# A change to a kernel

A Trainium2 kernel in raw Bass. Each change is traced through the code before it is run; then its result is given, and at the end why.

## The inputs

From the reference program:

~~~python
kernel_name = 'mk_adj_preln_d2_adj_r2_20bb8a'
~~~

The reference program's inputs, by name, type and shape:

~~~text
x: float32 [8, 1024, 128]
adj: float32 [1024, 1024]
L0_gnn_Ws: float32 [3, 128, 128]
L0_gnn_bias: float32 [128]
L1_gnn_weight_1: float32 [128, 128, 7]
~~~

## The kernel

This version passes the check below. Parts that the changes do not touch are left out, as marked.

~~~python
from contextlib import ExitStack
import concourse.bass as bass
from concourse import mybir
F32 = mybir.dt.float32
F16 = mybir.dt.float16
BF16 = mybir.dt.bfloat16
I32 = mybir.dt.int32
ALU = mybir.AluOpType
ACT = mybir.ActivationFunctionType
AX = mybir.AxisListType
ABSMAX = bass.bass_isa.ReduceOp.absmax
P = 128
EXPONENT = 0x7F800000
TINY = 2.0 ** -100
PART = 2.0 ** 14
H_SCALE = 2.0 ** 11
EPS = 1e-5
def build(nc, x, adj_t, w0, bias, w1, out):
    T2, _, HC = x.shape
    M = T2 // 2
    N = M * P
    F = bias.shape[0]
    HB = HC // F
    NB = [3, 4]
    DIAG = N + P
    J1 = 2 * M
    LOADS = M // 2
    BOUND = PART / (F * 2)
    adj_pairs = adj_t.rearrange("(i k p) m -> i p k m", p=P, k=2)
    x_pairs = x.rearrange("(i k) p n -> i p k n", k=2)
    with ExitStack() as ctx:
        def sb(name, shape, dt=F32):
            return ctx.enter_context(nc.sbuf_tensor(name, shape, dt))
        def sem(name):
            return ctx.enter_context(nc.semaphore(name))
        G = sb("G", [P, 3, 2 * M, HC])
        work = sb("work", [P, 4 * N])
        stage = [work[:, h * 2 * N:(h + 1) * 2 * N].rearrange("p (k m) -> p k m", k=2) for h in range(2)]
# ... lines 39 to 42 left out
        ATh_all = sb("ATh", [P, M * DIAG], F16)
        ATl_all = sb("ATl", [P, M * DIAG], F16)
        ATh, ATl = (t[:, 0:M * N].rearrange("p (k m) -> p k m", k=M) for t in (ATh_all, ATl_all))
        ATh_diag, ATl_diag = (t[:, :].rearrange("p (k m) -> p k m", m=DIAG)[:, :, 0:P]
                              for t in (ATh_all, ATl_all))
        ADh = sb("ADh", [P, M, P], F16)
        ADl = sb("ADl", [P, M, P], F16)
# ... lines 50 to 52 left out
        w0_in = sb("w0_in", [P, 3, F])
# ... lines 54 to 58 left out
        offdiag = sb("offdiag", [P, P], F16)
        bias_b = sb("bias_b", [P, F])
        deg_sb = Zl[1][0:1, 0:2 * N // HC, :].rearrange("p m n -> p (m n)").bitcast(F32)
# ... lines 62 to 69 left out
        asum = [sb(f"asum{h}", [P, 2]) for h in range(2)]
        ascale = [sb(f"ascale{h}", [P, 2]) for h in range(2)]
# ... lines 72 to 92 left out
        pw = sb("pw", [P, 16, 6])
        psA = ctx.enter_context(nc.psum_tensor("psA", [P, 2, 512], F32))
        psT = ctx.enter_context(nc.psum_tensor("psT", [P, 2, 512], F32))
        psW = ctx.enter_context(nc.psum_tensor("psW", [P, HB, 512], F32))
        deg_row = [psA[0:1, v, :] for v in range(2)]
# ... lines 98 to 105 left out
        S = {n: sem(n) for n in names}
# ... lines 107 to 112 left out
        def tile(j, t):
            return G[:, j, t, :]
        def by_batch(ap):
            return ap.rearrange("p (b f) -> p b f", f=F)
        def two_batches(ap, e):
            return by_batch(ap)[:, 2 * e:2 * e + 2, :]
        TARGET = [1, 0, 2, 1, 0]
        SOURCE = {0: 2, 2: 1, 3: 1, 6: 2, 7: 2, 8: 1, 9: 1}
        SPLIT_NO = {0: 0, 2: 1, 3: 2, 6: 3, 7: 4, 8: 5, 9: 6}
        block = ctx.enter_context(nc.Block())
        @block.sync
        def _(sp):
            sp.dma_start(w0_in[:, :, :], w0.rearrange("k i o -> i k o")).then_inc(w_in0, 16)
            def load_x(i):
                if i >= 2:
                    sp.wait_ge(x_in[i % 2], 16 * (i // 2))
                sp.dma_start(G[:, 0, 2 * i:2 * i + 2, :], x_pairs[i]).then_inc(x_in[i % 2], 16)
            def load_adj(i):
                if i >= 2:
                    sp.wait_ge(at_lo, 2 * (i - 1))
                sp.dma_start(stage[i % 2], adj_pairs[i]).then_inc(adj_in[i % 2], 16)
            load_x(0)
            load_adj(0)
            sp.dma_start(bias_b[:, :], bias.partition_broadcast(P)).then_inc(bias_in, 16)
            load_x(1)
            load_adj(1)
            load_x(2)
            for i in range(2, LOADS):
                load_x(i + 1)
                load_adj(i)
            for i in range(LOADS + 1, 2 * LOADS):
                load_x(i)
            sp.dma_start(w1_in[:, :, :], w1.rearrange("k i o -> i k o")).then_inc(w_in1, 16)
            with sp.Fori(0, 2 * M) as t:
                sp.wait_ge(bank_free, t + 8 * M + 3)
                sp.dma_start(out[t], tile(0, t)).then_inc(out_done, 16)
            sp.wait_ge(out_done, 16 * 2 * M)
        @block.gpsimd
        def _(pool):
            nc.gpsimd.memset(ident[:, :], 0.0).then_inc(consts, 1)
            nc.gpsimd.memset(offdiag[:, :], 1.0).then_inc(consts, 1)
            nc.gpsimd.memset(one[:, :], 1.0).then_inc(consts, 1)
            pool.wait_ge(consts, 3)
            for t, v in ((ident, 1.0), (offdiag, 0.0)):
                nc.gpsimd.affine_select(out=t[:, :], in_=t[:, :], compare_op=ALU.not_equal, fill=v, base=0,
                                        pattern=[[-1, P]], channel_multiplier=1).then_inc(consts, 1)
            pool.wait_ge(w_max, 1)
            nc.gpsimd.partition_all_reduce(wgmax[:, 0:1], wmax[:, 0:1], P, ABSMAX).then_inc(w_gmax, 1)
            pool.wait_ge(consts, 5)
            pool.wait_ge(bias_in, 16)
            def add_bias(t):
                pool.wait_ge(xn_done, t + 1)
                pool.nop(nofuse=True)
                nc.gpsimd.tensor_tensor(by_batch(tile(0, t)), by_batch(tile(0, t)),
                                        bias_b[:, :].unsqueeze(1).broadcast_to([P, HB, F]), ALU.add).then_inc(bias_added, 1)
            with pool.Fori(0, LOADS) as i:
                add_bias(2 * i)
                add_bias(2 * i + 1)
                for v in range(2):
                    k = 2 * i + v
                    for at, ad, ready in ((ATh_diag, ADh, at_hi), (ATl_diag, ADl, at_lo)):
                        pool.wait_ge(ready, k + 1)
                        nc.gpsimd.tensor_copy(ad[:, k, :], at[:, k, :]).then_inc(ad_copied, 1)
                    pool.wait_ge(ad_copied, 2 * k + 2)
                    pool.nop(nofuse=True)
                    for at in (ATh_diag, ATl_diag):
                        last = nc.gpsimd.tensor_tensor(at[:, k, :], at[:, k, :], offdiag[:, :], ALU.mult)
                    last.then_inc(at_masked, 1)
            for v in range(2):
                add_bias(M + v)
            pool.wait_ge(f_max, 1)
            for i in range(2):
                nc.gpsimd.partition_all_reduce(fgmax[:, i:i + 1], fmax[:, i:i + 1], P, ABSMAX).then_inc(f_gmax, 1)
            with pool.Fori(M + 2, 2 * M) as t:
                add_bias(t)
            pool.wait_ge(w_max, 2)
            nc.gpsimd.partition_all_reduce(wgmax[:, 1:2], wmax[:, 1:2], P, ABSMAX).then_inc(w_gmax, 1)
            for n, q in enumerate(q for q in SPLIT_NO if q):
                pool.wait_ge(half_max, n + 1)
                c = q % 2
                nc.gpsimd.partition_all_reduce(hgmax[:, c:c + 1], hmax[:, c:c + 1], P, ABSMAX).then_inc(half_gmax, 1)
        @block.scalar
        def _(act):
            def deviation(call, v):
                act.wait_ge(ln_var, call + 1)
                nc.scalar.activation(sd[:, v, :], var[:, v, :], ACT.Sqrt).then_inc(ln_sd, 1)
            def normalise(tiles):
                for t, u in tiles:
                    for b in range(HB):
                        last = nc.scalar.activation(xn[u][:, b * F:(b + 1) * F], tile(0, t)[:, b * F:(b + 1) * F],
                                                    ACT.Identity, scale=rstd[:, u, b:b + 1], bias=shift[:, u, b:b + 1])
                    last.then_inc(xn_done, 1)
            def transposed_hi(j, u):
                act.wait_ge(xT_done, j + 1)
                nc.scalar.activation(hTh[u][:, :], psT[:, u, :], ACT.Relu).then_inc(hT_hi, 1)
            def columns(j, t, layer, z=None, m=None, halves=(0, 1)):
                k = NB[layer] - 1
                addends = slice(F, (k if z is not None else k + 1) * F)
                for e in halves:
                    act.wait_ge(hw_done, 2 * j + e + 1)
                    if z is not None:
                        nc.scalar.activation(two_batches(Zh[z][:, m, :], e), psW[:, 2 * e:2 * e + 2, k * F:(k + 1) * F],
                                             ACT.Copy, scale=zw[:, layer, bass.ds(m, 1)])
                    ps = psW[:, 2 * e:2 * e + 2, addends].rearrange("p b (k f) -> p k b f", f=F)
                    to = G[:, 1:1 + ps.shape[1], t, 2 * e * F:2 * (e + 1) * F].rearrange("p k (b f) -> p k b f", f=F)
                    nc.scalar.activation(to, ps, ACT.Copy, scale=wback[:, layer:layer + 1]).then_inc(cols_done, 1)
            def weights_hi(layer):
                act.wait_ge(w_scale, layer + 1)
                nc.scalar.activation(Wh[layer][:, :], wcat[layer][:, 0:NB[layer], :].rearrange("p k o -> p (k o)"),
                                     ACT.Copy, scale=wscale[:, layer:layer + 1]).then_inc(w_hi, 1)
            def split_hi_tile(q, m):
                c = q % 2
                scale = zscale0[:, :] if q == 0 else zscale[:, c, :]
                nc.scalar.activation(Zh[q % 3][:, m, :], tile(SOURCE[q], m + c * M), ACT.Copy,
                                     scale=scale[:, bass.ds(m, 1)]).then_inc(z_hi, 1)
            def split_hi(q):
                act.wait_ge(scale_ready, SPLIT_NO[q] + 1)
                if q == 0:
                    for m in range(M):
                        split_hi_tile(q, m)
                else:
                    with act.Fori(0, M) as m:
                        split_hi_tile(q, m)
            def column_sums(r):
                act.wait_ge(adj_in[r % 2], 16 * (r // 2 + 1))
                for v in range(2):
                    last = nc.scalar.activation(junk[v], stage[r % 2][:, v, :], ACT.Abs, accum_out=asum[r % 2][:, v:v + 1])
                last.then_inc(a_sum, 1)
            def adjacency_hi(r):
                act.wait_ge(a_scale, r + 1)
                for v in range(2):
                    nc.scalar.activation(ATh[:, 2 * r + v, :], stage[r % 2][:, v, :], ACT.Copy,
                                         scale=ascale[r % 2][:, v:v + 1]).then_inc(at_hi, 1)
            deviation(0, slice(0, 2))
            column_sums(0)
            act.wait_ge(ln_shift, 1)
            normalise([(0, 0)])
            weights_hi(0)
            normalise([(1, 1)])
            deviation(1, slice(0, 2))
            for r in range(2 * LOADS + 1):
                def finish(v):
                    if r:
                        z, m = (1, 2 * (r - 1) + v - M) if r > LOADS else (None, None)
                        columns(2 * (r - 1) + v, 2 * (r - 1) + v, 0, z, m)
                def transposed(v):
                    if r < 2 * LOADS:
                        transposed_hi(2 * r + v, v)
                def normalise_next(v):
                    if r < 2 * LOADS - 1:
                        if v == 0:
                            act.wait_ge(ln_shift, r + 2)
                        normalise([(2 * (r + 1) + v, v)])
                finish(0)
                transposed(0)
                if r == 0:
                    transposed(1)
                    adjacency_hi(0)
                normalise_next(0)
                if r == LOADS:
                    act.wait_ge(degrees, LOADS)
                    nc.scalar.copy(deg_sb[0:1, 512:2 * 512], deg_row[1]).then_inc(deg_copied, 1)
                finish(1)
                if r:
                    transposed(1)
                if r == LOADS:
                    act.wait_ge(dinv_step, 1)
                    nc.scalar.activation(root[:, :], root_in[:, :], ACT.Sqrt).then_inc(dinv_step, 1)
                normalise_next(1)
                if r < 2 * LOADS - 2:
                    deviation(r + 2, slice(0, 2))
                if 0 < r < LOADS:
                    adjacency_hi(r)
                if r < LOADS - 1:
                    column_sums(r + 1)
                if r == LOADS:
                    split_hi(0)
                    act.wait_ge(f_scaled, 1)
            weights_hi(1)
            split_hi(2)
            def follow(c, m, u, last=False):
                j = m - 1 + J1 + c * M
                finished = (j, m - 1 + c * M, 1, (4 + c) % 3, m - 1)
                transposed_hi(j, 1 - u)
                deviation(j + 1 - J1 + 2 * LOADS, u)
                columns(*finished, halves=(0,))
                act.wait_ge(ln_shift, j + 1 - J1 + 2 * LOADS + 1)
                normalise([(m + c * M, u)])
                if c == 1 and last:
# ... lines 302 to 328 left out
                split_hi(q)
        @block.tensor
        def _(pe):
            def products(q, m, bank, ks, arriving=False, first=0, final=M - 1):
                zh, zl = Zh[q % 3], Zl[q % 3]
                for k in ks:
                    if arriving:
                        pe.wait_ge(z_lo, k + 1)
                    for a, z in ((ATh, zh), (ATh, zl), (ATl, zh)):
                        last = nc.tensor.matmul(psA[:, bank, :], a[:, k, bass.ts(m, P)], z[:, k, :],
                                                start=(k == first and z is zh and a is ATh),
                                                stop=(k == final and a is ATl))
                if ks[-1] == final:
                    last.then_inc(mm_done, 1)
            def chain_transpose(j, u):
                pe.wait_ge(xn_done, j + 1)
                pe.wait_ge(hT_lo, j + 1)
                for b in range(HB):
                    last = nc.tensor.transpose(psT[:, u, b * F:(b + 1) * F], xn[u][:, b * F:(b + 1) * F], ident[:, :])
                last.then_inc(xT_done, 1)
            def chain_weights(j, u, layer, halves=(0, 1)):
                pe.wait_ge(hT_hi, j + 1)
                n = NB[layer] * F
                for e in halves:
                    pe.wait_ge(psW_free, 2 * j + e + 1)
                    for b in (2 * e, 2 * e + 1):
                        for w in (Wh, Wl):
                            nc.tensor.matmul(psW[:, b, 0:n], hTh[u][:, b * F:(b + 1) * F], w[layer][:, :],
                                             start=(w is Wh), stop=False)
                    pe.wait_ge(hT_lo, j + 3)
                    for b in (2 * e, 2 * e + 1):
                        last = nc.tensor.matmul(psW[:, b, 0:n], hTl[u][:, b * F:(b + 1) * F], Wh[layer][:, :],
                                                start=False, stop=True)
                    last.then_inc(hw_done, 1)
            def slot(q, m, bank):
                pe.wait_ge(bank_free, m + q * M + 1)
                products(q, m, bank, range(M))
            def slot_with_chain(q, m, bank, j, u, last_tile=None):
                pe.wait_ge(bank_free, m + q * M + 1)
                products(q, m, bank, range(M - 2))
                chain_transpose(j, u)
                products(q, m, bank, range(M - 2, M - 1))
                if last_tile is not None:
                    pe.wait_ge(z_lo, last_tile)
                products(q, m, bank, range(M - 1, M))
                chain_weights(j, u, 1)
            pe.wait_ge(consts, 5)
            def pair_transpose(r):
                for v in range(2):
                    chain_transpose(2 * r + v, v)
            def pair_degrees(r):
                for k in (2 * r, 2 * r + 1):
                    pe.wait_ge(at_masked, k + 1)
                    for a in (ATh, ATl):
                        for n in range(2):
                            last = nc.tensor.matmul(deg_row[n], abackb[:, k:k + 1], a[:, k, n * 512:(n + 1) * 512],
                                                    start=(k == 0 and a is ATh), stop=(k == M - 1 and a is ATl))
                last.then_inc(degrees, 1)
            for r in range(LOADS):
                pair_transpose(r)
                if r:
                    chain_weights(2 * r - 1, 1, 0)
                else:
                    pe.wait_ge(w_lo, 1)
                chain_weights(2 * r, 0, 0)
                if r:
                    pair_degrees(r - 1)
            pair_transpose(LOADS)
            chain_weights(M - 1, 1, 0, halves=(0,))
            pair_degrees(LOADS - 1)
            chain_weights(M - 1, 1, 0, halves=(1,))
            pe.wait_ge(deg_copied, 2)
            for m in range(M):
                last = nc.tensor.matmul(deg_ps[:, m:m + 1], deg_sb[0:1, m * P:(m + 1) * P], one[0:1, :], start=True, stop=True)
            last.then_inc(deg_ready, 1)
            chain_weights(M, 0, 0)
            pair_transpose(LOADS + 1)
            pe.wait_ge(deg_read, 3)
            pe.wait_ge(bank_free, 1)
            products(0, 0, 0, range(M), arriving=True)
            for s in range(1, LOADS + 1):
                r = LOADS + s
                if 1 < s < LOADS:
                    pair_transpose(r)
                pe.wait_ge(bank_free, s + 1)
                products(0, s, s % 2, range(M // 2))
                chain_weights(2 * r - 1, 1, 0)
                products(0, s, s % 2, range(M // 2, M))
                if s < LOADS:
                    chain_weights(2 * r, 0, 0)
            for m in range(LOADS + 1, M):
                slot(0, m, m % 2)
            pe.wait_ge(zc_lo, 2 * M)
            with pe.Fori(0, LOADS) as i:
                for u in range(2):
                    slot(1, 2 * i + u, u)
            pe.wait_ge(w_lo, 2)
            for c in range(2):
                q = 2 + c
                z_all = M * (SPLIT_NO[q] + 1)
                if c == 0:
                    pe.wait_ge(z_lo, z_all)
                    slot(q, 0, 0)
                    slot(q, 1, 1)
                    chain_transpose(J1, 0)
                    pe.wait_ge(bank_free, 2 + q * M + 1)
                    products(q, 2, 0, range(2))
                    chain_weights(J1, 0, 1)
# ... lines 437 to 440 left out
                else:
                    pe.wait_ge(z_lo, z_all - 1)
                    slot_with_chain(q, 0, 0, J1 + M - 1, 1, last_tile=z_all)
                    slot_with_chain(q, 1, 1, J1 + M, 0)
# ... lines 445 to 447 left out
                        m = 2 * i + (1 if u else 2)
                        slot_with_chain(q, m, u, m - 1 + J1 + c * M, 1 - u)
                slot_with_chain(q, M - 1, 1, M - 2 + J1 + c * M, 0)
            pe.wait_ge(zc_lo, 4 * M)
            pe.wait_ge(bank_free, 4 * M + 1)
            products(4, 0, 0, range(1, M - 1), first=1, final=0)
            chain_transpose(J1 + 2 * M - 1, 1)
# ... lines 455 to 462 left out
            slot(4, M - 1, 1)
            for q in range(5, 10):
                if q == 5:
                    pe.wait_ge(zc_lo, 6 * M)
                else:
                    pe.wait_ge(z_lo, M * (SPLIT_NO[q] + 1))
                with pe.Fori(0, LOADS) as i:
                    for u in range(2):
                        slot(q, 2 * i + u, u)
        @block.vector
        def _(dve):
            def powers(src, n, w, call):
                t = pw[:, n, :]
                nc.vector.tensor_scalar(t[:, 0:w], src, TINY, None, ALU.max).then_inc(pow2_step, 1)
                dve.wait_ge(pow2_step, 3 * call + 1)
                nc.vector.tensor_scalar(t[:, 2:2 + w].bitcast(I32), t[:, 0:w].bitcast(I32), EXPONENT, None,
                                        ALU.bitwise_and).then_inc(pow2_step, 1)
                dve.wait_ge(pow2_step, 3 * call + 2)
                nc.vector.reciprocal(t[:, 4:4 + w], t[:, 2:2 + w]).then_inc(pow2_step, 1)
                dve.wait_ge(pow2_step, 3 * call + 3)
                return t[:, 2:2 + w], t[:, 4:4 + w]
            CALL = {"w0": 0, "f0": 1 + LOADS, "w1": 2 + LOADS, 2: 3 + LOADS, "f1": 4 + LOADS,
                    3: 5 + LOADS, 6: 6 + LOADS, 7: 7 + LOADS, 8: 8 + LOADS, 9: 9 + LOADS}
            SLOT_OF_PW = {k: n for n, k in enumerate(["a0", "a1", *CALL])}
            def weights_cat(layer):
                return wcat[layer][:, 0:NB[layer], :].rearrange("p k o -> p (k o)")
            def weights_maximum(layer):
                dve.wait_ge(w_combined, 2 * layer + 1)
                if layer == 0:
                    dve.wait_ge(w_combined, 2)
                nc.vector.tensor_reduce(wmax[:, layer:layer + 1], weights_cat(layer), AX.X, ALU.max,
                                        apply_absolute_value=True).then_inc(w_max, 1)
            def weights_scale(layer):
                dve.wait_ge(w_gmax, layer + 1)
                p, rp = powers(wgmax[:, layer:layer + 1], SLOT_OF_PW[f"w{layer}"], 1, CALL[f"w{layer}"])
                nc.vector.tensor_scalar(wback[:, layer:layer + 1], p, 1.0 / (PART * H_SCALE), None, ALU.mult)
                nc.vector.tensor_scalar(wscale[:, layer:layer + 1], rp, PART, None, ALU.mult).then_inc(w_scale, 1)
            def weights_lo(layer):
                dve.wait_ge(w_scale, layer + 1)
                dve.wait_ge(w_hi, layer + 1)
                nc.vector.scalar_tensor_tensor(Wl[layer][:, :], weights_cat(layer), wscale[:, layer:layer + 1],
                                               Wh[layer][:, :], ALU.mult, ALU.subtract).then_inc(w_lo, 1)
# ... lines 505 to 518 left out
            def factors(call, v):
                dve.wait_ge(ln_sd, call + 1)
                nc.vector.reciprocal(r0[:, v, :], sd[:, v, :]).then_inc(ln_r0, 1)
                dve.wait_ge(ln_r0, call + 1)
                nc.vector.tensor_tensor(nt[:, v, :], r0[:, v, :], var[:, v, :], ALU.mult).then_inc(ln_n1, 1)
                dve.wait_ge(ln_n1, call + 1)
                nc.vector.scalar_tensor_tensor(nt2[:, v, :], nt[:, v, :], -0.5 * H_SCALE, r0[:, v, :],
                                               ALU.mult, ALU.mult).then_inc(ln_n2, 1)
                dve.wait_ge(ln_n2, call + 1)
                nc.vector.scalar_tensor_tensor(rstd[:, v, :], nt2[:, v, :], 1.5 * H_SCALE, r0[:, v, :],
                                               ALU.add, ALU.mult).then_inc(ln_rstd, 1)
                dve.wait_ge(ln_rstd, call + 1)
                nc.vector.scalar_tensor_tensor(shift[:, v, :], moments[:, v, :, 0], -1.0, rstd[:, v, :],
                                               ALU.mult, ALU.mult).then_inc(ln_shift, 1)
            def transposed_lo(j, u):
                dve.wait_ge(hT_hi, j + 1)
                nc.vector.scalar_tensor_tensor(hTl[u][:, :], psT[:, u, :], 0.0, hTh[u][:, :],
                                               ALU.max, ALU.subtract).then_inc(hT_lo, 1)
# ... lines 537 to 550 left out
            def evacuate(q, m, bank):
                p, c = q // 2, q % 2
                g = m + q * M
                t = tile(TARGET[p], m + c * M)
                back = alpha0[:, p // 2, :] if p in (0, 2) else alpha[:, c, :]
                dve.wait_ge(mm_done, g + 1)
                nc.vector.scalar_tensor_tensor(t, psA[:, bank, :], back[:, bass.ds(m, 1)], t,
                                               ALU.mult, ALU.add).then_inc(bank_free, 1)
                if p in (0, 2, 3):
                    dve.wait_ge(bank_free, g + 3)
                    nc.vector.tensor_reduce(tmax[:, c, bass.ds(m, 1)], t, AX.X, ALU.max,
                                            apply_absolute_value=True).then_inc(row_max, 1)
# ... lines 563 to 569 left out
            def half_scale(q):
# ... lines 571 to 573 left out
                nc.vector.tensor_scalar(zscale[:, c, :], frow[:, layer, :], rp, PART, ALU.mult,
                                        ALU.mult).then_inc(scale_ready, 1)
                nc.vector.tensor_scalar(zback[:, c:c + 1], pq, 1.0 / PART, None, ALU.mult).then_inc(hm_step, 1)
                dve.wait_ge(hm_step, 2 * n)
                nc.vector.tensor_scalar(alpha[:, c, :], avec[:, layer, :], zback[:, c:c + 1], None, ALU.mult)
                dve.wait_ge(scale_ready, n + 1)
            def split_lo_tile(q, m):
                c = q % 2
                scale = zscale0[:, :] if q == 0 else zscale[:, c, :]
                dve.wait_ge(z_hi, m + M * SPLIT_NO[q] + 1)
                nc.vector.scalar_tensor_tensor(Zl[q % 3][:, m, :], tile(SOURCE[q], m + c * M),
                                               scale[:, bass.ds(m, 1)], Zh[q % 3][:, m, :],
                                               ALU.mult, ALU.subtract).then_inc(z_lo, 1)
            def split_lo(q, first, n):
                if q == 0:
                    for m in range(first, first + n):
                        split_lo_tile(q, m)
                else:
                    with dve.Fori(first, first + n) as m:
                        split_lo_tile(q, m)
            def layer_scale(layer):
                dve.wait_ge(f_gmax, layer + 1)
                wp = pw[:, SLOT_OF_PW[f"w{layer}"], :]
                pf, rpf = powers(fgmax[:, layer:layer + 1], SLOT_OF_PW[f"f{layer}"], 1, CALL[f"f{layer}"])
                f = fb[:, 2 * layer:2 * layer + 1]
                b = fb[:, 2 * layer + 1:2 * layer + 2]
                nc.vector.tensor_scalar(f, rpf, wp[:, 4:5], BOUND, ALU.mult, ALU.mult).then_inc(f_step, 1)
                nc.vector.tensor_scalar(b, pf, wp[:, 2:3], 1.0 / BOUND, ALU.mult, ALU.mult).then_inc(f_step, 1)
                dve.wait_ge(f_step, 2 * layer + 2)
                if layer == 0:
                    nc.vector.tensor_scalar(zscale0[:, :], frow[:, 0, :], f, None, ALU.mult).then_inc(scale_ready, 1)
                nc.vector.tensor_scalar(zw[:, layer, :], frow[:, layer, :], f, wback[:, layer:layer + 1],
                                        ALU.mult, ALU.mult).then_inc(f_scaled, 1)
                nc.vector.tensor_scalar(alpha0[:, layer, :], avec[:, layer, :], b, None, ALU.mult).then_inc(f_scaled, 1)
                dve.wait_ge(f_scaled, 2 * layer + 2)
            nc.vector.memset(avec[:, 1, :], 1.0).then_inc(bank_free, 2)
            nc.vector.memset(tmax[:, :, :], 0.0).then_inc(hT_lo, 2)
            nc.vector.memset(pw[:, 0, :], 0.0).then_inc(psW_free, 2)
            dve.wait_ge(w_in0, 16)
            nc.vector.tensor_tensor(w0_in[:, 0, :], w0_in[:, 0, :], w0_in[:, 2, :], ALU.subtract).then_inc(w_combined, 1)
            nc.vector.tensor_scalar(w0_in[:, 2, :], w0_in[:, 2, :], 2.0, None, ALU.mult).then_inc(w_combined, 1)
            def degree_factors():
                dve.wait_ge(deg_ready, 1)
                nc.vector.tensor_scalar(positive[:, :], deg_ps, 0.0, None, ALU.is_gt).then_inc(deg_read, 1)
                nc.vector.tensor_scalar(root_in[:, :], deg_ps, 0.0, None, ALU.is_le).then_inc(deg_read, 1)
                dve.wait_ge(deg_read, 2)
                nc.vector.tensor_tensor(deg[:, :], positive[:, :], deg_ps, ALU.mult).then_inc(deg_read, 1)
# ... lines 621 to 641 left out
                nc.vector.tensor_scalar(avec[:, 0, :], dinv[:, :], -1.0, None, ALU.mult)
            def pair_statistics(r):
                dve.wait_ge(x_in[r % 2], 16 * (r // 2 + 1))
                statistics(r, [(2 * r, 0), (2 * r + 1, 1)], slice(0, 2))
            def column_scales(r):
                h = r % 2
                dve.wait_ge(a_sum, r + 1)
                p, rp = powers(asum[h][:, :], h, 2, r + 1)
                nc.vector.tensor_scalar(ascale[h][:, :], rp, PART, None, ALU.mult).then_inc(a_scale, 1)
                nc.vector.tensor_scalar(aback[:, 2 * r:2 * r + 2], p, 1.0 / PART, None, ALU.mult)
                nc.vector.tensor_scalar(abackb[:, 2 * r:2 * r + 2], p, 1.0 / PART, None, ALU.mult)
            pair_statistics(0)
            weights_maximum(0)
            factors(0, slice(0, 2))
            weights_scale(0)
            column_scales(0)
            pair_statistics(1)
            weights_lo(0)
            for r in range(2 * LOADS + 1):
                def finish(v):
                    if r:
                        z, m = (1, 2 * (r - 1) + v - M) if r > LOADS else (None, None)
                        first_columns(2 * (r - 1) + v, 2 * (r - 1) + v, 0, z, m)
                def transposed(v):
                    if r < 2 * LOADS:
                        transposed_lo(2 * r + v, v)
                def next_factors(n):
                    if n < 2 * LOADS:
                        dve.wait_ge(xn_done, 2 * n)
                        factors(n, slice(0, 2))
                if r == 0:
                    next_factors(1)
                finish(0)
                transposed(0)
                if r > LOADS:
                    evacuate(0, r - LOADS - 1, (r - LOADS - 1) % 2)
                if r < 2 * LOADS - 2:
                    pair_statistics(r + 2)
                if r == LOADS:
                    dve.wait_ge(degrees, LOADS)
                    nc.vector.tensor_copy(deg_sb[0:1, 0:512], deg_row[0]).then_inc(deg_copied, 1)
                finish(1)
                transposed(1)
                if r == LOADS:
                    degree_factors()
                if r < LOADS:
                    for v in range(2):
                        k = 2 * r + v
                        dve.wait_ge(at_hi, k + 1)
                        nc.vector.scalar_tensor_tensor(ATl[:, k, :], stage[r % 2][:, v, :], ascale[r % 2][:, v:v + 1],
                                                       ATh[:, k, :], ALU.mult, ALU.subtract).then_inc(at_lo, 1)
                        if v == 0:
                            next_factors(r + 2)
                if r < LOADS - 1:
                    column_scales(r + 1)
                if r == LOADS:
                    layer_scale(0)
                    split_lo(0, 0, M)
                if r >= LOADS:
                    next_factors(r + 2)
            dve.wait_ge(w_in1, 16)
            nc.vector.tensor_tensor(w1_in[:, 1:4, :], w1_in[:, 1:4, :], w1_in[:, 4:7, :], ALU.add).then_inc(w_combined, 1)
            weights_maximum(1)
            weights_scale(1)
            weights_lo(1)
            for m in range(LOADS, M):
                evacuate(0, m, m % 2)
            half_maximum(2)
            evacuate(1, 0, 0)
# ... lines 711 to 771 left out
_INS = ["x", "adj", "L0_gnn_Ws", "L0_gnn_bias", "L1_gnn_weight_1"]
def kernel(**inputs):
# ... lines 774 to 779 left out
    B, N, F = a["x"].shape
# ... lines 781 to 784 left out
    for name in _INS:
        v = _np.ascontiguousarray(a[name])
        arrays[f"in_{name}_dram"] = v
        args.append(nc.dram_tensor(f"in_{name}_dram", v.shape, _mybir.dt.from_np(v.dtype), kind="ExternalInput").ap())
    shape = arrays["in_x_dram"].shape
    args.append(nc.dram_tensor("out_0_dram", shape, _mybir.dt.float32, kind="ExternalOutput").ap())
# ... lines 791 to 795 left out
~~~

## The check

Each version is built for the chip and then run in the instruction-level simulator with its race detector on. The run must end, and the outputs must be finite and agree with the reference within bounds. A version can fail by a data race, a semaphore race, a deadlock, NaN or inf, wrong values, a read of memory that it has not written, or a refusal by the build. The simulator fills memory that was never written with NaN and refuses most reads of bytes that still belong to an earlier tile.

## Change 1, to the kernel above

~~~diff
--- before.py
+++ after.py
@@ -25,6 +25,7 @@
     DIAG = N + P
     J1 = 2 * M
     LOADS = M // 2
+    EARLY = 2
     BOUND = PART / (F * 2)
     adj_pairs = adj_t.rearrange("(i k p) m -> i p k m", p=P, k=2)
     x_pairs = x.rearrange("(i k) p n -> i p k n", k=2)
@@ -119,10 +120,13 @@
         TARGET = [1, 0, 2, 1, 0]
         SOURCE = {0: 2, 2: 1, 3: 1, 6: 2, 7: 2, 8: 1, 9: 1}
         SPLIT_NO = {0: 0, 2: 1, 3: 2, 6: 3, 7: 4, 8: 5, 9: 6}
+        def tiles_split(q):
+            return 0 if q == 0 else EARLY + M * (SPLIT_NO[q] - 1)
+        def parts_from_psum(tiles):
+            return 2 * (tiles - EARLY)
         block = ctx.enter_context(nc.Block())
         @block.sync
         def _(sp):
-            sp.dma_start(w0_in[:, :, :], w0.rearrange("k i o -> i k o")).then_inc(w_in0, 16)
             def load_x(i):
                 if i >= 2:
                     sp.wait_ge(x_in[i % 2], 16 * (i // 2))
@@ -131,16 +135,16 @@
                 if i >= 2:
                     sp.wait_ge(at_lo, 2 * (i - 1))
                 sp.dma_start(stage[i % 2], adj_pairs[i]).then_inc(adj_in[i % 2], 16)
+            load_adj(0)
+            sp.dma_start(w0_in[:, :, :], w0.rearrange("k i o -> i k o")).then_inc(w_in0, 16)
             load_x(0)
-            load_adj(0)
+            load_adj(1)
+            load_x(1)
             sp.dma_start(bias_b[:, :], bias.partition_broadcast(P)).then_inc(bias_in, 16)
-            load_x(1)
-            load_adj(1)
             load_x(2)
             for i in range(2, LOADS):
-                load_x(i + 1)
                 load_adj(i)
-            for i in range(LOADS + 1, 2 * LOADS):
+            for i in range(3, 2 * LOADS):
                 load_x(i)
             sp.dma_start(w1_in[:, :, :], w1.rearrange("k i o -> i k o")).then_inc(w_in1, 16)
             with sp.Fori(0, 2 * M) as t:
@@ -165,25 +169,27 @@
                 pool.nop(nofuse=True)
                 nc.gpsimd.tensor_tensor(by_batch(tile(0, t)), by_batch(tile(0, t)),
                                         bias_b[:, :].unsqueeze(1).broadcast_to([P, HB, F]), ALU.add).then_inc(bias_added, 1)
-            with pool.Fori(0, LOADS) as i:
-                add_bias(2 * i)
-                add_bias(2 * i + 1)
-                for v in range(2):
-                    k = 2 * i + v
-                    for at, ad, ready in ((ATh_diag, ADh, at_hi), (ATl_diag, ADl, at_lo)):
-                        pool.wait_ge(ready, k + 1)
-                        nc.gpsimd.tensor_copy(ad[:, k, :], at[:, k, :]).then_inc(ad_copied, 1)
-                    pool.wait_ge(ad_copied, 2 * k + 2)
-                    pool.nop(nofuse=True)
-                    for at in (ATh_diag, ATl_diag):
-                        last = nc.gpsimd.tensor_tensor(at[:, k, :], at[:, k, :], offdiag[:, :], ALU.mult)
-                    last.then_inc(at_masked, 1)
+            def mask(k):
+                for at, ad, ready in ((ATh_diag, ADh, at_hi), (ATl_diag, ADl, at_lo)):
+                    pool.wait_ge(ready, k + 1)
+                    nc.gpsimd.tensor_copy(ad[:, k, :], at[:, k, :]).then_inc(ad_copied, 1)
+                pool.wait_ge(ad_copied, 2 * k + 2)
+                pool.nop(nofuse=True)
+                for at in (ATh_diag, ATl_diag):
+                    last = nc.gpsimd.tensor_tensor(at[:, k, :], at[:, k, :], offdiag[:, :], ALU.mult)
+                last.then_inc(at_masked, 1)
+            with pool.Fori(0, M - 2) as k:
+                mask(k)
             for v in range(2):
-                add_bias(M + v)
+                add_bias(v)
+            for v in range(2):
+                mask(M - 2 + v)
+            for v in range(2):
+                add_bias(2 + v)
             pool.wait_ge(f_max, 1)
             for i in range(2):
                 nc.gpsimd.partition_all_reduce(fgmax[:, i:i + 1], fmax[:, i:i + 1], P, ABSMAX).then_inc(f_gmax, 1)
-            with pool.Fori(M + 2, 2 * M) as t:
+            with pool.Fori(4, 2 * M) as t:
                 add_bias(t)
             pool.wait_ge(w_max, 2)
             nc.gpsimd.partition_all_reduce(wgmax[:, 1:2], wmax[:, 1:2], P, ABSMAX).then_inc(w_gmax, 1)
@@ -227,12 +233,8 @@
                                      scale=scale[:, bass.ds(m, 1)]).then_inc(z_hi, 1)
             def split_hi(q):
                 act.wait_ge(scale_ready, SPLIT_NO[q] + 1)
-                if q == 0:
-                    for m in range(M):
-                        split_hi_tile(q, m)
-                else:
-                    with act.Fori(0, M) as m:
-                        split_hi_tile(q, m)
+                with act.Fori(0, M) as m:
+                    split_hi_tile(q, m)
             def column_sums(r):
                 act.wait_ge(adj_in[r % 2], 16 * (r // 2 + 1))
                 for v in range(2):
@@ -243,18 +245,30 @@
                 for v in range(2):
                     nc.scalar.activation(ATh[:, 2 * r + v, :], stage[r % 2][:, v, :], ACT.Copy,
                                          scale=ascale[r % 2][:, v:v + 1]).then_inc(at_hi, 1)
+            column_sums(0)
+            adjacency_hi(0)
+            column_sums(1)
+            adjacency_hi(1)
             deviation(0, slice(0, 2))
-            column_sums(0)
             act.wait_ge(ln_shift, 1)
             normalise([(0, 0)])
+            column_sums(2)
+            normalise([(1, 1)])
+            adjacency_hi(2)
             weights_hi(0)
-            normalise([(1, 1)])
+            transposed_hi(0, 0)
+            column_sums(3)
+            transposed_hi(1, 1)
             deviation(1, slice(0, 2))
-            for r in range(2 * LOADS + 1):
+            adjacency_hi(3)
+            act.wait_ge(ln_shift, 2)
+            normalise([(2, 0), (3, 1)])
+            deviation(2, slice(0, 2))
+            for r in range(1, 2 * LOADS + 1):
                 def finish(v):
-                    if r:
-                        z, m = (1, 2 * (r - 1) + v - M) if r > LOADS else (None, None)
-                        columns(2 * (r - 1) + v, 2 * (r - 1) + v, 0, z, m)
+                    t = 2 * (r - 1) + v
+                    z, m = (t // M, t % M) if t >= EARLY else (None, None)
+                    columns(t, t, 0, z, m)
                 def transposed(v):
                     if r < 2 * LOADS:
                         transposed_hi(2 * r + v, v)
@@ -263,31 +277,25 @@
                         if v == 0:
                             act.wait_ge(ln_shift, r + 2)
                         normalise([(2 * (r + 1) + v, v)])
+                if r == 2:
+                    act.wait_ge(scale_ready, 1)
+                    for m in range(EARLY):
+                        split_hi_tile(0, m)
+                    act.wait_ge(f_scaled, 1)
                 finish(0)
-                transposed(0)
-                if r == 0:
-                    transposed(1)
-                    adjacency_hi(0)
-                normalise_next(0)
-                if r == LOADS:
+                if r == 1:
                     act.wait_ge(degrees, LOADS)
                     nc.scalar.copy(deg_sb[0:1, 512:2 * 512], deg_row[1]).then_inc(deg_copied, 1)
+                transposed(0)
+                normalise_next(0)
                 finish(1)
-                if r:
-                    transposed(1)
-                if r == LOADS:
+                transposed(1)
+                if r == 1:
                     act.wait_ge(dinv_step, 1)
                     nc.scalar.activation(root[:, :], root_in[:, :], ACT.Sqrt).then_inc(dinv_step, 1)
                 normalise_next(1)
                 if r < 2 * LOADS - 2:
                     deviation(r + 2, slice(0, 2))
-                if 0 < r < LOADS:
-                    adjacency_hi(r)
-                if r < LOADS - 1:
-                    column_sums(r + 1)
-                if r == LOADS:
-                    split_hi(0)
-                    act.wait_ge(f_scaled, 1)
             weights_hi(1)
             split_hi(2)
             def follow(c, m, u, last=False):
@@ -329,11 +337,9 @@
                 split_hi(q)
         @block.tensor
         def _(pe):
-            def products(q, m, bank, ks, arriving=False, first=0, final=M - 1):
+            def products(q, m, bank, ks, first=0, final=M - 1):
                 zh, zl = Zh[q % 3], Zl[q % 3]
                 for k in ks:
-                    if arriving:
-                        pe.wait_ge(z_lo, k + 1)
                     for a, z in ((ATh, zh), (ATh, zl), (ATl, zh)):
                         last = nc.tensor.matmul(psA[:, bank, :], a[:, k, bass.ts(m, P)], z[:, k, :],
                                                 start=(k == first and z is zh and a is ATh),
@@ -346,10 +352,10 @@
                 for b in range(HB):
                     last = nc.tensor.transpose(psT[:, u, b * F:(b + 1) * F], xn[u][:, b * F:(b + 1) * F], ident[:, :])
                 last.then_inc(xT_done, 1)
-            def chain_weights(j, u, layer, halves=(0, 1)):
+            def chain_weights(j, u, layer):
                 pe.wait_ge(hT_hi, j + 1)
                 n = NB[layer] * F
-                for e in halves:
+                for e in range(2):
                     pe.wait_ge(psW_free, 2 * j + e + 1)
                     for b in (2 * e, 2 * e + 1):
                         for w in (Wh, Wl):
@@ -384,48 +390,60 @@
                             last = nc.tensor.matmul(deg_row[n], abackb[:, k:k + 1], a[:, k, n * 512:(n + 1) * 512],
                                                     start=(k == 0 and a is ATh), stop=(k == M - 1 and a is ATl))
                 last.then_inc(degrees, 1)
-            for r in range(LOADS):
-                pair_transpose(r)
-                if r:
-                    chain_weights(2 * r - 1, 1, 0)
+            def first_slots(k):
+                if k < EARLY:
+                    pe.wait_ge(z_lo, k + 1)
                 else:
-                    pe.wait_ge(w_lo, 1)
-                chain_weights(2 * r, 0, 0)
-                if r:
-                    pair_degrees(r - 1)
-            pair_transpose(LOADS)
-            chain_weights(M - 1, 1, 0, halves=(0,))
+                    pe.wait_ge(zc_lo, parts_from_psum(k + 1))
+                for m in range(2):
+                    products(0, m, m, range(k, k + 1))
+            pair_transpose(0)
+            pe.wait_ge(w_lo, 1)
+            chain_weights(0, 0, 0)
+            for r in range(LOADS - 1):
+                pair_degrees(r)
+            pair_transpose(1)
             pair_degrees(LOADS - 1)
-            chain_weights(M - 1, 1, 0, halves=(1,))
+            chain_weights(1, 1, 0)
             pe.wait_ge(deg_copied, 2)
             for m in range(M):
                 last = nc.tensor.matmul(deg_ps[:, m:m + 1], deg_sb[0:1, m * P:(m + 1) * P], one[0:1, :], start=True, stop=True)
             last.then_inc(deg_ready, 1)
-            chain_weights(M, 0, 0)
-            pair_transpose(LOADS + 1)
+            chain_weights(2, 0, 0)
             pe.wait_ge(deg_read, 3)
-            pe.wait_ge(bank_free, 1)
-            products(0, 0, 0, range(M), arriving=True)
-            for s in range(1, LOADS + 1):
-                r = LOADS + s
-                if 1 < s < LOADS:
+            pe.wait_ge(bank_free, 2)
+            for r in range(2, LOADS + 1):
+                pair_transpose(r)
+                if r == 2:
+                    for k in range(EARLY):
+                        first_slots(k)
+                chain_weights(2 * r - 1, 1, 0)
+                first_slots(2 * r - 2)
+                chain_weights(2 * r, 0, 0)
+                if r < LOADS:
+                    first_slots(2 * r - 1)
+            for m in range(2, LOADS + 2):
+                r = LOADS - 1 + m
+                if r < 2 * LOADS:
                     pair_transpose(r)
-                pe.wait_ge(bank_free, s + 1)
-                products(0, s, s % 2, range(M // 2))
+                if m == 2:
+                    first_slots(M - 1)
+                pe.wait_ge(bank_free, m + 1)
+                products(0, m, m % 2, range(M // 2))
                 chain_weights(2 * r - 1, 1, 0)
-                products(0, s, s % 2, range(M // 2, M))
-                if s < LOADS:
+                products(0, m, m % 2, range(M // 2, M))
+                if r < 2 * LOADS:
                     chain_weights(2 * r, 0, 0)
-            for m in range(LOADS + 1, M):
+            for m in range(LOADS + 2, M):
                 slot(0, m, m % 2)
-            pe.wait_ge(zc_lo, 2 * M)
+            pe.wait_ge(zc_lo, parts_from_psum(2 * M))
             with pe.Fori(0, LOADS) as i:
                 for u in range(2):
                     slot(1, 2 * i + u, u)
             pe.wait_ge(w_lo, 2)
             for c in range(2):
                 q = 2 + c
-                z_all = M * (SPLIT_NO[q] + 1)
+                z_all = tiles_split(q) + M
                 if c == 0:
                     pe.wait_ge(z_lo, z_all)
                     slot(q, 0, 0)
@@ -448,7 +466,7 @@
                         m = 2 * i + (1 if u else 2)
                         slot_with_chain(q, m, u, m - 1 + J1 + c * M, 1 - u)
                 slot_with_chain(q, M - 1, 1, M - 2 + J1 + c * M, 0)
-            pe.wait_ge(zc_lo, 4 * M)
+            pe.wait_ge(zc_lo, parts_from_psum(3 * M))
             pe.wait_ge(bank_free, 4 * M + 1)
             products(4, 0, 0, range(1, M - 1), first=1, final=0)
             chain_transpose(J1 + 2 * M - 1, 1)
@@ -463,9 +481,9 @@
             slot(4, M - 1, 1)
             for q in range(5, 10):
                 if q == 5:
-                    pe.wait_ge(zc_lo, 6 * M)
+                    pe.wait_ge(zc_lo, parts_from_psum(4 * M))
                 else:
-                    pe.wait_ge(z_lo, M * (SPLIT_NO[q] + 1))
+                    pe.wait_ge(z_lo, tiles_split(q) + M)
                 with pe.Fori(0, LOADS) as i:
                     for u in range(2):
                         slot(q, 2 * i + u, u)
@@ -481,7 +499,7 @@
                 nc.vector.reciprocal(t[:, 4:4 + w], t[:, 2:2 + w]).then_inc(pow2_step, 1)
                 dve.wait_ge(pow2_step, 3 * call + 3)
                 return t[:, 2:2 + w], t[:, 4:4 + w]
-            CALL = {"w0": 0, "f0": 1 + LOADS, "w1": 2 + LOADS, 2: 3 + LOADS, "f1": 4 + LOADS,
+            CALL = {"w0": 2, "f0": 1 + LOADS, "w1": 2 + LOADS, 2: 3 + LOADS, "f1": 4 + LOADS,
                     3: 5 + LOADS, 6: 6 + LOADS, 7: 7 + LOADS, 8: 8 + LOADS, 9: 9 + LOADS}
             SLOT_OF_PW = {k: n for n, k in enumerate(["a0", "a1", *CALL])}
             def weights_cat(layer):
@@ -580,17 +598,13 @@
             def split_lo_tile(q, m):
                 c = q % 2
                 scale = zscale0[:, :] if q == 0 else zscale[:, c, :]
-                dve.wait_ge(z_hi, m + M * SPLIT_NO[q] + 1)
+                dve.wait_ge(z_hi, m + tiles_split(q) + 1)
                 nc.vector.scalar_tensor_tensor(Zl[q % 3][:, m, :], tile(SOURCE[q], m + c * M),
                                                scale[:, bass.ds(m, 1)], Zh[q % 3][:, m, :],
                                                ALU.mult, ALU.subtract).then_inc(z_lo, 1)
             def split_lo(q, first, n):
-                if q == 0:
-                    for m in range(first, first + n):
-                        split_lo_tile(q, m)
-                else:
-                    with dve.Fori(first, first + n) as m:
-                        split_lo_tile(q, m)
+                with dve.Fori(first, first + n) as m:
+                    split_lo_tile(q, m)
             def layer_scale(layer):
                 dve.wait_ge(f_gmax, layer + 1)
                 wp = pw[:, SLOT_OF_PW[f"w{layer}"], :]
@@ -608,7 +622,7 @@
                 dve.wait_ge(f_scaled, 2 * layer + 2)
             nc.vector.memset(avec[:, 1, :], 1.0).then_inc(bank_free, 2)
             nc.vector.memset(tmax[:, :, :], 0.0).then_inc(hT_lo, 2)
-            nc.vector.memset(pw[:, 0, :], 0.0).then_inc(psW_free, 2)
+            nc.vector.memset(pw[:, 15, :], 0.0).then_inc(psW_free, 2)
             dve.wait_ge(w_in0, 16)
             nc.vector.tensor_tensor(w0_in[:, 0, :], w0_in[:, 0, :], w0_in[:, 2, :], ALU.subtract).then_inc(w_combined, 1)
             nc.vector.tensor_scalar(w0_in[:, 2, :], w0_in[:, 2, :], 2.0, None, ALU.mult).then_inc(w_combined, 1)
@@ -646,65 +660,75 @@
             def column_scales(r):
                 h = r % 2
                 dve.wait_ge(a_sum, r + 1)
-                p, rp = powers(asum[h][:, :], h, 2, r + 1)
+                p, rp = powers(asum[h][:, :], h, 2, r if r < 2 else r + 1)
                 nc.vector.tensor_scalar(ascale[h][:, :], rp, PART, None, ALU.mult).then_inc(a_scale, 1)
                 nc.vector.tensor_scalar(aback[:, 2 * r:2 * r + 2], p, 1.0 / PART, None, ALU.mult)
                 nc.vector.tensor_scalar(abackb[:, 2 * r:2 * r + 2], p, 1.0 / PART, None, ALU.mult)
+            def adjacency_lo(r):
+                for v in range(2):
+                    k = 2 * r + v
+                    dve.wait_ge(at_hi, k + 1)
+                    nc.vector.scalar_tensor_tensor(ATl[:, k, :], stage[r % 2][:, v, :], ascale[r % 2][:, v:v + 1],
+                                                   ATh[:, k, :], ALU.mult, ALU.subtract).then_inc(at_lo, 1)
+            def next_factors(n):
+                if n < 2 * LOADS:
+                    if n:
+                        dve.wait_ge(xn_done, 2 * n)
+                    factors(n, slice(0, 2))
+            column_scales(0)
+            weights_maximum(0)
+            adjacency_lo(0)
             pair_statistics(0)
-            weights_maximum(0)
-            factors(0, slice(0, 2))
+            column_scales(1)
+            next_factors(0)
+            adjacency_lo(1)
             weights_scale(0)
-            column_scales(0)
             pair_statistics(1)
+            column_scales(2)
+            adjacency_lo(2)
             weights_lo(0)
-            for r in range(2 * LOADS + 1):
+            transposed_lo(0, 0)
+            column_scales(3)
+            transposed_lo(1, 1)
+            next_factors(1)
+            adjacency_lo(3)
+            pair_statistics(2)
+            next_factors(2)
+            for r in range(1, 2 * LOADS + 1):
                 def finish(v):
-                    if r:
-                        z, m = (1, 2 * (r - 1) + v - M) if r > LOADS else (None, None)
-                        first_columns(2 * (r - 1) + v, 2 * (r - 1) + v, 0, z, m)
+                    t = 2 * (r - 1) + v
+                    z, m = (t // M, t % M) if t >= EARLY else (None, None)
+                    first_columns(t, t, 0, z, m)
                 def transposed(v):
                     if r < 2 * LOADS:
                         transposed_lo(2 * r + v, v)
-                def next_factors(n):
-                    if n < 2 * LOADS:
-                        dve.wait_ge(xn_done, 2 * n)
-                        factors(n, slice(0, 2))
-                if r == 0:
-                    next_factors(1)
+                if r == 1:
+                    dve.wait_ge(degrees, LOADS)
+                    nc.vector.tensor_copy(deg_sb[0:1, 0:512], deg_row[0]).then_inc(deg_copied, 1)
                 finish(0)
                 transposed(0)
-                if r > LOADS:
-                    evacuate(0, r - LOADS - 1, (r - LOADS - 1) % 2)
+                if r == LOADS + 1:
+                    for m in range(2):
+                        evacuate(0, m, m)
+                elif r > LOADS + 1:
+                    evacuate(0, r - LOADS, (r - LOADS) % 2)
                 if r < 2 * LOADS - 2:
                     pair_statistics(r + 2)
-                if r == LOADS:
-                    dve.wait_ge(degrees, LOADS)
-                    nc.vector.tensor_copy(deg_sb[0:1, 0:512], deg_row[0]).then_inc(deg_copied, 1)
+                if r == 1:
+                    degree_factors()
                 finish(1)
                 transposed(1)
-                if r == LOADS:
-                    degree_factors()
-                if r < LOADS:
-                    for v in range(2):
-                        k = 2 * r + v
-                        dve.wait_ge(at_hi, k + 1)
-                        nc.vector.scalar_tensor_tensor(ATl[:, k, :], stage[r % 2][:, v, :], ascale[r % 2][:, v:v + 1],
-                                                       ATh[:, k, :], ALU.mult, ALU.subtract).then_inc(at_lo, 1)
-                        if v == 0:
-                            next_factors(r + 2)
-                if r < LOADS - 1:
-                    column_scales(r + 1)
-                if r == LOADS:
+                if r == 1:
                     layer_scale(0)
-                    split_lo(0, 0, M)
-                if r >= LOADS:
-                    next_factors(r + 2)
+                    for m in range(EARLY):
+                        split_lo_tile(0, m)
+                next_factors(r + 2)
             dve.wait_ge(w_in1, 16)
             nc.vector.tensor_tensor(w1_in[:, 1:4, :], w1_in[:, 1:4, :], w1_in[:, 4:7, :], ALU.add).then_inc(w_combined, 1)
             weights_maximum(1)
             weights_scale(1)
             weights_lo(1)
-            for m in range(LOADS, M):
+            for m in range(LOADS + 1, M):
                 evacuate(0, m, m % 2)
             half_maximum(2)
             evacuate(1, 0, 0)
~~~

### Trace

1. The diff in order:
 - `EARLY = 2`, `tiles_split`, `parts_from_psum`: thresholds for `z_hi`, `z_lo`, `zc_lo`.
 - SP: `load_adj(0)` goes first, `bias_b` later, and `load_x(3)` onward after the last `load_adj`.
 - Pool: `mask(k)` for 0..5, then `add_bias` 0,1, mask 6,7, `add_bias` 2,3, the f reduction, `add_bias` 4..15.
 - ACT: all four adjacency rounds run before the loop, and the loop starts at r=1. Only tiles 0,1 of q=0 are split from `G`; the others come from `psW`.
 - PE: the `arriving` and `halves` options go. Degrees come early, and `first_slots(k)` accumulates banks 0 and 1 of `psA` together.
 - DVE: the `w0` call number becomes 2, the memset moves to `pw[:,15]`, and `adjacency_lo`, `next_factors`, `degree_factors` and the evacuations move.
 Two `deg_row` halves of 512 give N=1024, so M=8, LOADS=4, J1=16.

2. Can the SP reorder stall or overwrite `stage`? `load_adj(2)` waits `at_lo` 2 and `load_adj(3)` waits 4. The `at_lo` increments follow `dve.wait_ge(at_hi, k + 1)`, so both readers of the stage are finished. `adjacency_lo(1)` needs x pair 0 only, and that load is issued earlier. `load_x(3)` waits `x_in[1]` 16 and is first needed by `pair_statistics(3)` at r=1. No stall.

3. Do ACT and DVE block each other before the loop? ACT: sums 0, hi 0, sums 1, hi 1, deviation 0. DVE: scales 0, lo 0, statistics 0, scales 1, factors 0. ACT hi 1 waits `a_scale` 2, given after statistics 0, which needs only DMA. Factors 0 waits `ln_sd` 1, given after hi 1. Next, `column_scales(2)` waits `a_sum` 3; ACT reaches it after `ln_shift` 1. `adjacency_lo(2)` waits `at_hi` 5,6, and ACT passes tile 1 and then does hi 2. `transposed_lo(0,0)`, scales 3, `transposed_lo(1,1)`, factors 1 match ACT's `transposed_hi(0,0)`, sums 3, `transposed_hi(1,1)`, deviation 1. `adjacency_lo(3)` has `at_hi` 7,8 before ACT waits `ln_shift` 2, which factors 1 already gave. Every wait has its giver.

4. Is `ascale[0]` rewritten by scales 2 too soon? `adjacency_lo(0)` waited for `at_hi` 2, so ACT has read it, and DVE's own reads come before later DVE instructions whose `pow2_step` increments it waits for in `powers` ahead of the rewrite. The DVE read-after-write of `ascale` is ordered through `a_scale` → ACT → `at_hi`, a real semaphore path. `asum[0]` is rewritten by sums 2 after ACT waited for `a_scale` 1, which follows its reader.

5. `pow2_step`: the calls now run a0=0, a1=1, w0=2, a2=3, a3=4, f0=5, w1=6. `r if r < 2 else r + 1` gives 0,1,3,4. Each call adds 3, so the waits match. The `pw` slots used are 0..11; slot 15 lies inside 16 and is free.

6. Statistics buffers: factors 1 waits `xn_done` 2 and factors 2 waits 4, before `rstd` and `shift` are overwritten. ACT gives 4 by `normalise([(2, 0), (3, 1)])`. `xn[0]` is free because `transposed_hi(0,0)` waited `xT_done` 1; `xn[1]` likewise with 2. In the loop, `ln_shift, r + 2` at r=1 is 3, given by factors 2. At r=6 it is 8, given by factors 7 at r=5. The internals of `statistics` are left out.

7. Degrees on PE: `chain_weights(0,0,0)` needs `hT_lo` 3, which is 2 from the memset plus tile 0. `pair_degrees(0..2)` need `at_masked` 2,4,6, from the Pool `Fori`, which depends on no normalisation. `pair_transpose(1)` needs `xn_done` 4 and `hT_lo` 4. `pair_degrees(3)` needs masks 6,7, which follow `add_bias(1)`, so `xn_done` 2. `abackb` is written before each pair's `at_lo` in DVE's FIFO, and `at_lo` → `at_masked` orders PE.

8. Can r=1 form a cycle? DVE waits `degrees` 4, which PE gives before `chain_weights(1,1,0)`. DVE's finish of tile 0 frees `psW` (its counts are inside `first_columns`, left out), so PE meets `psW_free` 3,4. ACT does columns 0, then copies `deg_row[1]`. PE passes `deg_copied` 2 and gives `deg_ready`. DVE's `degree_factors` needs ACT's square root; before it ACT needs `hw_done` 4 and `xT_done` 4, neither of which needs DVE's finish of tile 1. Moving `degree_factors` ahead of `finish(1)` closes no loop. The rest of `degree_factors` is left out.

9. PSUM: PE waits `deg_copied` 2 before `deg_ps` and `deg_read` 3 plus `bank_free` 2 before the products; the placement of `deg_ps` is left out, and the wait covers all three shown reads.

10. Split: `layer_scale(0)` waits `f_gmax` 1; Pool gives it after `add_bias(3)`, so `xn_done` 4, already given before r=1. ACT at r=2 waits `scale_ready` 1 and splits `tile(2, 0..1)`. Those tiles were written by `columns` with z None, which covers `G[:,1:3]`. DVE issues `scale_ready` after finishing tile 1, as it formerly followed the last split tile; the `cols_done` wait itself is inside `first_columns`, not printed. ACT is past `f_scaled` 1 before it reads `zw` for tile 2. Does anything read the now unwritten `G[:,2,t]` for t≥2 in layer 0? The q=0 split stops at tile 1, and q=2 and 3 have source 1. The target 2 of q=4,5 is refilled by layer 1 columns with k=3. No printed reader remains.

11. `first_slots`: does opening two groups at once spoil accumulation? They use `psA[:, 0]` and `psA[:, 1]`, different banks, and the Trainium skill's PSUM page confines a `first_mm` clear to one bank. `start` is true only at k=0; `mm_done` rises only at k=7, for m=0 then m=1. k=0,1 wait `z_lo` 1,2, given by ACT at the top of r=2 and DVE at the end of r=1. k=2 waits `zc_lo` 2, k=5 waits 8, k=7 waits 12: six PSUM tiles at two parts each, tile 7 finishing at DVE r=4.

12. Middle trip, PE r=3: `pair_transpose(3)` needs `xn_done` 8 and `hT_lo` 8. `chain_weights(5)` needs `psW_free` 11,12, from DVE's finish of tile 4 at r=3. `first_slots(4)` waits `zc_lo` 6, also tile 4. `chain_weights(6)` needs tile 5 finished, which follows `hw_done` 11,12. Forward only.

13. m=2 with r=5: `first_slots(7)` gives `mm_done` 2. DVE at r=5 finishes tile 8, does `transposed_lo(10)`, whose transpose PE placed before `first_slots(7)`, and evacuates 0 and 1. `bank_free` becomes 3 then 4, matching `m + 1` for m=2,3. m=4 waits 5, from evacuation 2 at r=6. m=5 with r=8 waits 6, from evacuation 3 at r=7, and `chain_weights(15)` needs tile 14 finished at r=8, whose weights PE did at m=4. Evacuation 4 at r=8 needs `mm_done` 5, given at m=4. The tail evacuates 5..7; slots 6,7 wait 7,8. Each tile is evacuated once.

14. Later thresholds: `z_hi` and `z_lo` start q=2 at 2, q=3 at 10, q=6 at 18, following `tiles_split`. `zc_lo` is 28 for q=1, 44 for q=4, 60 for q=5, i.e. 14, 22 and 30 tiles times two. Left-out PE, ACT and DVE lines may hold further waits on these semaphores; nothing printed shows one.

15. Shared storage: `deg_sb` lies in `Zl[1]`; PE reads it before `deg_ready`, while `Z[1]` is first written for tile 8 at r=5. `Zh[2]` is written after `scale_ready`, later than every `stage` reader. `junk` is not printed, but its last write, sums 3, precedes the loop.

16. Forecast: every printed wait is reachable and every recount agrees. The riskiest new access is the two open accumulations in `psA` on `Zh[0]` and `Zl[0]` tiles written by the chain; it closes by `pe.wait_ge(zc_lo, parts_from_psum(k + 1))` and separate banks. What remains is the hidden bodies. The version is expected to pass.

Verdict before the run: it passes the check (chance of passing: 83 in 100).

### Result

The version passed the check.

## Why change 1 passed

A near version failed with a data race:

~~~text
RaceCondition: Single-core race (core 0)
WRITE(pw) without proper synchronization with prior op WRITE(pw) which is DVE instruction #3, but this WRITE is only synchronized with DVE instructions through #0.
Prior Instruction I-3994 : DVE Memset out=[dt.float32@pw_set:[[96, 128], [1, 6]]] mode=Const constant=0  update:S[psW_free]+=2
[cut]
~~~

From that version to this one:

~~~diff
--- before.py
+++ after.py
@@ -353,8 +353,8 @@
                     last = nc.tensor.transpose(psT[:, u, b * F:(b + 1) * F], xn[u][:, b * F:(b + 1) * F], ident[:, :])
                 last.then_inc(xT_done, 1)
-            def chain_weights(j, u, layer, halves=(0, 1)):
+            def chain_weights(j, u, layer):
                 pe.wait_ge(hT_hi, j + 1)
                 n = NB[layer] * F
-                for e in halves:
+                for e in range(2):
                     pe.wait_ge(psW_free, 2 * j + e + 1)
                     for b in (2 * e, 2 * e + 1):
@@ -404,7 +404,6 @@
                 pair_degrees(r)
             pair_transpose(1)
-            chain_weights(1, 1, 0, halves=(0,))
             pair_degrees(LOADS - 1)
-            chain_weights(1, 1, 0, halves=(1,))
+            chain_weights(1, 1, 0)
             pe.wait_ge(deg_copied, 2)
             for m in range(M):
@@ -624,5 +623,5 @@
             nc.vector.memset(avec[:, 1, :], 1.0).then_inc(bank_free, 2)
             nc.vector.memset(tmax[:, :, :], 0.0).then_inc(hT_lo, 2)
-            nc.vector.memset(pw[:, 0, :], 0.0).then_inc(psW_free, 2)
+            nc.vector.memset(pw[:, 15, :], 0.0).then_inc(psW_free, 2)
             dve.wait_ge(w_in0, 16)
             nc.vector.tensor_tensor(w0_in[:, 0, :], w0_in[:, 0, :], w0_in[:, 2, :], ALU.subtract).then_inc(w_combined, 1)
~~~

The change makes `column_scales(0)` the first DVE work after the set-up, so its `powers(asum[h][:, :], h, 2, ...)` writes `pw[:, 0, :]` early. Up to that write DVE has waited only on `w_in0` (a DMA) and on `a_sum`. ACT raises `a_sum` after waiting only for `adj_in`, so neither wait follows the start-up memset. That memset exists to raise `psW_free` by 2. It is harmless here because it now targets `pw[:, 15, :]`: `SLOT_OF_PW` has 2 + 10 = 12 entries, slots 0 to 11, so no call uses slot 15.

The near version kept `memset(pw[:, 0, :], 0.0)`. Its message names that memset, DVE instruction #3, as the earlier WRITE and says the later one is synchronized only through #0. The later write is likely the `tensor_scalar(... TINY ...)` of `column_scales(0)`; the message does not name it. The rule behind the message: two DVE writes to the same bytes need a semaphore path or an explicit drain between them, and queue order does not count.

The starting kernel had the same memset. There `weights_maximum(0)` ran before `column_scales(0)`, and its waits for `w_combined` 1 and 2 come from DVE instructions issued after the memset. The `halves` hunks touch no `pw`; they put all of `chain_weights(1, 1, 0)`, with its wait for `psW_free` 3, behind `pair_degrees(LOADS - 1)`, which DVE needs before `finish(0)` raises `psW_free`.

On a chip. No chip run of this version is shown, and a pass in the simulator leaves that open.

The trace in hindsight. The forecast was right. Some clauses are inexact, these two among them, and neither changes the outcome. Step 7 says the Pool `Fori` depends on no normalisation, but its masks 4 and 5 wait for `at_hi` 5 and 6, which ACT gives in `adjacency_hi(2)` after normalising tiles 0 and 1; no loop forms, since those tiles wait for no mask. Step 11 names ACT as a giver of `z_lo`, but ACT gives `z_hi`, and only DVE raises `z_lo`. The counts of steps 5 and 11 to 14 recompute: `pow2_step` calls 0, 1, 3, 4 with w0 at 2; `zc_lo` 2, 8, 12, then 28, 44, 60; `bank_free` 3 to 8.

The deciding place was only brushed. Step 5 records that slot 15 "is free" but does not ask why the memset left slot 0 or what orders it before `column_scales(0)`. Step 16 names the two `psA` accumulations as the riskiest access instead.

Steps 3, 6, 8, 9, 10, 14 and 15 rest partly on left-out lines (`statistics`, `first_columns`, `degree_factors`, the placement of `deg_ps`, `junk`). The pass settles those doubts for the simulator only.

To carry over. When a change moves an engine's first write to a scratch buffer forward, list the waits that engine has passed since the start-up memsets and check that one follows any memset of the same bytes, even on the same queue. A memset kept only for its semaphore increment should target bytes that nothing else writes, or have a semaphore path or an explicit drain between it and the next write to those bytes.
